# Message pass of the relational layer: how far ahead the vector engine builds the scaled one-hots, and where the scalar engine copies the transposed node window

A Trainium2 kernel in raw Bass, reviewed for correctness before it was run.

## The reference

~~~python
import numpy as np
import jax
import jax.numpy as jnp
def _softmax(x, axis=-1):
    return jax.nn.softmax(x, axis=axis)
def _gelu(x):
    return jax.nn.gelu(x, approximate=True)
def _silu(x):
    return jax.nn.silu(x)
def _sigmoid(x):
    return jax.nn.sigmoid(x)
def _layernorm(x, axis=-1, eps=1e-05):
    m = jnp.mean(x, axis=axis, keepdims=True)
    v = jnp.var(x, axis=axis, keepdims=True)
    return (x - m) / jnp.sqrt(v + eps)
def _scatter_add(tgt, idx, src, axis=0):
    return tgt.at[idx].add(src)
def _segment_sum(src, seg, n):
    return jax.ops.segment_sum(src, seg, n)
kernel_name = 'mk_gnn_resnorm_d2_gnn_r8_94ab34'
def setup_inputs(seed: int=0):
    np.random.seed(seed)
    _w = jnp.asarray
    def _rec_inputs():
        import jax
        import jax.numpy as jnp
        _gk = jax.random.key(seed)
        x = -0.000202 + 1 * jax.random.normal(jax.random.fold_in(_gk, 1), (6250, 128), jnp.float32)
        src = jax.random.randint(jax.random.fold_in(_gk, 2), (100000,), 0, 6250, jnp.int32)
        dst = jnp.minimum((6250 * jax.random.uniform(jax.random.fold_in(_gk, 3), (100000,)) ** 2.0).astype(jnp.int32), 49999)
        _o = jnp.argsort(dst, stable=True)
        src = src[_o]
        dst = dst[_o]
        edge_type_32 = jax.random.randint(jax.random.fold_in(_gk, 12), (100000,), 0, 32, jnp.int32)
        edge_weight1 = jax.random.uniform(jax.random.fold_in(_gk, 13), (100000, 1), jnp.float32, 0.0, 0.999998)
        return (x, src, dst, edge_type_32, edge_weight1)
    x, src, dst, edge_type_32, edge_weight1 = _rec_inputs()
    def _L0_gnn_setup():
        import jax, jax.numpy as jnp
        import numpy as np
        N, E, D, F, R, B = (6250, 200000, 128, 128, 32, 8)
        key = jax.random.key(seed)
        ks = jax.random.split(key, 9)
        h = jax.random.normal(ks[0], (N, D), dtype=jnp.float32)
        src = jax.random.randint(ks[1], (E,), 0, N, dtype=jnp.int32)
        dst = jax.random.randint(ks[2], (E,), 0, N, dtype=jnp.int32)
        etype = jax.random.randint(ks[3], (E,), 0, R, dtype=jnp.int32)
        norm = jax.random.uniform(ks[4], (E, 1), dtype=jnp.float32)
        weight = jax.random.normal(ks[5], (B, D, F), dtype=jnp.float32) * (2.0 / (D + F)) ** 0.5
        w_comp = jax.random.normal(ks[6], (R, B), dtype=jnp.float32) * (2.0 / (R + B)) ** 0.5
        loop_weight = jax.random.normal(ks[7], (D, F), dtype=jnp.float32) * (2.0 / (D + F)) ** 0.5
        h_bias = jnp.zeros((F,), dtype=jnp.float32)
        return {'h': h, 'src': src, 'dst': dst, 'etype': etype, 'norm': norm, 'weight': weight, 'w_comp': w_comp, 'loop_weight': loop_weight, 'h_bias': h_bias}
    _L0_gnn_all = _L0_gnn_setup()
    _L0_gnn_in = {k: v for k, v in _L0_gnn_all.items() if k in ('weight', 'w_comp', 'loop_weight', 'h_bias')}
    del _L0_gnn_all
    def _L1_gnn_setup():
        import jax, jax.numpy as jnp
        import numpy as np
        N, E, C = (12500, 200000, 128)
        EPS = 1e-05
        def _bn(x, g, b):
            mu = jnp.mean(x, axis=0)
            var = jnp.mean((x - mu) ** 2, axis=0)
            return g * (x - mu) * jax.lax.rsqrt(var + EPS) + b
        key = jax.random.key(seed)
        ks = jax.random.split(key, 8)
        s = 1.0 / np.sqrt(C)
        return {'h': jax.random.normal(ks[0], (N, C), jnp.float32), 'src': jax.random.randint(ks[1], (E,), 0, N, jnp.int32), 'dst': jax.random.randint(ks[2], (E,), 0, N, jnp.int32), 'theta_w': jax.random.normal(ks[3], (C, C), jnp.float32) * s, 'phi_w': jax.random.normal(ks[4], (C, C), jnp.float32) * s, 'fc1_w': jax.random.normal(ks[5], (C, C), jnp.float32) * s, 'bn0_g': jnp.ones((C,), jnp.float32), 'bn0_b': jnp.zeros((C,), jnp.float32), 'bn1_g': jnp.ones((C,), jnp.float32), 'bn1_b': jnp.zeros((C,), jnp.float32)}
    _L1_gnn_all = _L1_gnn_setup()
    _L1_gnn_in = {k: v for k, v in _L1_gnn_all.items() if k in ('theta_w', 'phi_w', 'fc1_w', 'bn0_g', 'bn0_b', 'bn1_g', 'bn1_b')}
    del _L1_gnn_all
    return {'x': x, 'src': src, 'dst': dst, 'edge_type_32': edge_type_32, 'edge_weight1': edge_weight1, 'L0_gnn_weight': _L0_gnn_in['weight'], 'L0_gnn_w_comp': _L0_gnn_in['w_comp'], 'L0_gnn_loop_weight': _L0_gnn_in['loop_weight'], 'L0_gnn_h_bias': _L0_gnn_in['h_bias'], 'L1_gnn_theta_w': _L1_gnn_in['theta_w'], 'L1_gnn_phi_w': _L1_gnn_in['phi_w'], 'L1_gnn_fc1_w': _L1_gnn_in['fc1_w'], 'L1_gnn_bn0_g': _L1_gnn_in['bn0_g'], 'L1_gnn_bn0_b': _L1_gnn_in['bn0_b'], 'L1_gnn_bn1_g': _L1_gnn_in['bn1_g'], 'L1_gnn_bn1_b': _L1_gnn_in['bn1_b']}
def reference(x, src, dst, edge_type_32, edge_weight1, L0_gnn_weight, L0_gnn_w_comp, L0_gnn_loop_weight, L0_gnn_h_bias, L1_gnn_theta_w, L1_gnn_phi_w, L1_gnn_fc1_w, L1_gnn_bn0_g, L1_gnn_bn0_b, L1_gnn_bn1_g, L1_gnn_bn1_b):
    import jax
    import jax.numpy as jnp
    def _L0_gnn_ref(h, src, dst, etype, norm, weight, w_comp, loop_weight, h_bias):
        import jax, jax.numpy as jnp
        import numpy as np
        N, E, D, F, R, B = (6250, 200000, 128, 128, 32, 8)
        n_nodes, d_in = h.shape
        n_rels = w_comp.shape[0]
        W_rel = jnp.einsum('rb,bdf->rdf', w_comp, weight)
        seg = etype * n_nodes + dst
        agg = jax.ops.segment_sum(h[src] * norm, seg, num_segments=n_rels * n_nodes)
        agg = agg.reshape(n_rels, n_nodes, d_in)
        node_repr = jnp.einsum('rnd,rdf->nf', agg, W_rel)
        node_repr = node_repr + h_bias + h @ loop_weight
        return jax.nn.relu(node_repr)
    def _L1_gnn_ref(h, src, dst, theta_w, phi_w, fc1_w, bn0_g, bn0_b, bn1_g, bn1_b):
        import jax, jax.numpy as jnp
        import numpy as np
        N, E, C = (12500, 200000, 128)
        EPS = 1e-05
        def _bn(x, g, b):
            mu = jnp.mean(x, axis=0)
            var = jnp.mean((x - mu) ** 2, axis=0)
            return g * (x - mu) * jax.lax.rsqrt(var + EPS) + b
        n = h.shape[0]
        x_src = h[src]
        x_dst = h[dst]
        e = (x_dst - x_src) @ theta_w.T + x_src @ phi_w.T
        e = jax.nn.relu(_bn(e, bn0_g, bn0_b))
        e = e @ fc1_w.T
        e = jax.nn.relu(_bn(e, bn1_g, bn1_b))
        agg = jax.ops.segment_sum(e, dst, num_segments=n)
        cnt = jax.ops.segment_sum(jnp.ones((e.shape[0],), e.dtype), dst, num_segments=n)
        x = agg / jnp.maximum(cnt, 1.0)[:, None]
        return jax.nn.relu(x + h)
    x = _layernorm(x + _L0_gnn_ref(x, src, dst, edge_type_32, edge_weight1, L0_gnn_weight, L0_gnn_w_comp, L0_gnn_loop_weight, L0_gnn_h_bias), axis=-1)
    x = _layernorm(x + _L1_gnn_ref(x, src, dst, L1_gnn_theta_w, L1_gnn_phi_w, L1_gnn_fc1_w, L1_gnn_bn0_g, L1_gnn_bn0_b, L1_gnn_bn1_g, L1_gnn_bn1_b), axis=-1)
    return x
_drawn_inputs = setup_inputs
def setup_inputs(seed=0):
    import zlib
    import numpy as np
    out = dict(_drawn_inputs(seed))
    spreads = {'L0_gnn_h_bias': (0.0, 0.1),
     'L1_gnn_bn0_g': (1.0, 0.537),
     'L1_gnn_bn0_b': (0.0, 0.635),
     'L1_gnn_bn1_g': (1.0, 0.2),
     'L1_gnn_bn1_b': (0.0, 0.331)}
    factors = {}
    for name, (base, spread) in spreads.items():
        noise = np.random.default_rng([zlib.crc32(name.encode()), seed]).standard_normal(out[name].shape)
        drawn = base * np.exp(spread * noise) if base else spread * noise
        out[name] = jnp.asarray(drawn.astype(out[name].dtype))
    for name, factor in factors.items():
        out[name] = (out[name] * factor).astype(out[name].dtype)
    return out
~~~

## The kernel before

This version passed the check below.

Parts that the change does not touch are left out, as marked.

~~~python
from contextlib import ExitStack
import concourse.bass as bass
from concourse import mybir
P = 128
F32 = mybir.dt.float32
BF16 = mybir.dt.bfloat16
I32 = mybir.dt.int32
ALU = mybir.AluOpType
ACT = mybir.ActivationFunctionType
AX = mybir.AxisListType
EPS = 1e-5
D = 128
TILE = 128
TPC = 4
CHUNK = TILE * TPC
CPG = 4
TPG = TPC * CPG
GROUP = CHUNK * CPG
TNODES = 128
TNODES_BITS = 7
WIN = 80
TWIN = 24
WPB = 4
NK = P // TPC
SPAN = 1 << 13
# ... lines 26 to 35 left out
def gnn_kernel(nc, x, src, dst, etype, norm, weight, w_comp, loop_w, h_bias,
               theta, phi, fc1, g0, b0, g1, b1, out):
    N = x.shape[0]
    E = src.shape[0]
    R, B = w_comp.shape
    NW = (N + TNODES - 1) // TNODES
    NXW = (N + WIN - 1) // WIN
    NTW = (N + TWIN - 1) // TWIN
    LASTN = N - (NW - 1) * TNODES
    NBU = (NW + WPB - 1) // WPB
    NWP = NBU * WPB
    NG = (E + GROUP - 1) // GROUP
    NCH = NG * CPG
    NB = (NG * TPG + P - 1) // P
    FULLB = E // (P * TILE)
    LROWS = E // TILE - FULLB * P
    LEDGE = E % TILE
    LASTC = E - (NCH - 1) * CHUNK
    ZW = B * TWIN
    EB = NB * TILE
    EVEN, ODD = NG - NG // 2, NG // 2
    assert NG % 2 == 1 and NBU % 2 == 1 and NW % 2 == 1
    assert 0 < LASTC <= CHUNK and FULLB == NB - 1 and LEDGE and NW > (NBU - 1) * WPB
    assert TPC * R == P and NW == NG
    ctx = ExitStack()
    def sb(name, shape, dt=F32):
        return ctx.enter_context(nc.sbuf_tensor(name, shape, dt))
    def sem(name):
        return ctx.enter_context(nc.semaphore(name))
    with ctx:
        atab = nc.dram_tensor("atab", [NWP * TNODES, 3 * D], BF16, kind="Internal").ap()
        btab = nc.dram_tensor("btab", [NWP * TNODES, D], F32, kind="Internal").ap()
        digits_d = nc.dram_tensor("digits_d", [2, NB * P * TILE], BF16, kind="Internal").ap()
        bounds_d = nc.dram_tensor("bounds_d", [NB, NK], I32, kind="Internal").ap()
        pairs_d = nc.dram_tensor("pairs_d", [NB, P // 2], I32, kind="Internal").ap()
        reaches_d = nc.dram_tensor("reaches_d", [NB, P], I32, kind="Internal").ap()
        wide_d = nc.dram_tensor("wide_d", [NB, P // TPG], I32, kind="Internal").ap()
        spill = nc.dram_tensor("spill", [NG, P, GROUP], F32, kind="Internal").ap()
        X = sb("X", [P, NWP, D])
        ACC = sb("ACC", [P, NWP * TNODES])
# ... lines 76 to 96 left out
        G = sb("G", [P, 2, TPG, D])
# ... lines 98 to 119 left out
        xn = sb("xn", [P, 2, WPB * D])
        xT = sb("xT", [P, 2, WPB * D])
        bst = sb("bst", [P, 2, WPB * D])
        resid = sb("resid", [P, WPB * D])
        BIG_N = 14 * 1024
        BIG = sb("BIG", [P, BIG_N])
# ... lines 126 to 169 left out
        c_win = part(NK)[0:NB, :].bitcast(I32)
        c_tile, e_min, e_ext = (xT[0:NB, 0, P * k:P * (k + 1)] for k in range(3))
        e_int = xn[0:NB, 0, 0:2 * P].bitcast(I32)
        e_reach = xn[0:NB, 0, 2 * P:3 * P].bitcast(I32)
        e_wide = xn[0:NB, 0, 3 * P:3 * P + P // TPG].bitcast(I32)
        e_pair = xn[0:NB, 1, 0:P // 2].bitcast(mybir.dt.int16)
        PS = ctx.enter_context(nc.psum_tensor("PS", [P, 8, 512], F32))
# ... lines 177 to 211 left out
        xwin_ready = sem("xwin_ready")
        xwT_ps = sem("xwT_ps")
        xwT_ready = sem("xwT_ready")
        loop_ps = sem("loop_ps")
        loop_done = sem("loop_done")
# ... lines 217 to 299 left out
        def first_use(use):
            return isinstance(use, int) and use == 0
        def last(i, n):
            return isinstance(i, int) and i == n - 1
        def after(g, h, use, k):
            if k + 1 < CPG:
                return g, h, use, k + 1
# ... lines 307 to 330 left out
        def _(sp):
# ... lines 332 to 377 left out
            def load_windows(g, h, use):
                for k in range(CPG):
                    if k == CPG // 2 and not last(g, NG):
                        load_digits(g + 1, 1 - h)
                    reach = reach_of(sp, CPG * g + k)
# ... lines 383 to 465 left out
        def _(pe):
# ... lines 467 to 526 left out
            def add_messages(g, h, use):
                for k in range(CPG):
                    nxt = after(g, h, use, k)
                    if nxt:
                        scaled_sums(*nxt)
                    take(pe, z_copied)
                    take(pe, seg_free)
# ... lines 534 to 537 left out
                    if k == 0:
                        take(pe, xwin_ready)
                        take(pe, loop_done)
                        pe.transpose(PS[:, 7, 0:P], xn[:, h, 0:D], ident[:, :]).then_inc(xwT_ps, 1)
                    if k == 2:
                        take(pe, xwT_ready)
                        pe.matmul(PS[:, 7, P:2 * P], loop_s[:, :], xT[:, h, 0:D], start=True, stop=True).then_inc(loop_ps, 1)
                def tile(j, reach):
                    def further(i):
# ... lines 547 to 556 left out
            def turn_sums(u, s, use):
                take(pe, accw_ready)
                take(pe, accw_used)
                for w in range(WPB):
                    mm = pe.transpose(PS[:, s, w * D:(w + 1) * D], xT[:, s, w * D:(w + 1) * D], ident[:, :])
                mm.then_inc(sums_turned, 1)
            by_pairs(pe, NBU, turn_sums)
            def node_tables(u, s, use):
# ... lines 565 to 569 left out
                for half, bank, free, full in ((0, 4 + s, a_split, a_ps), (1, 6 + s, b_copied, b_ps)):
                    take(pe, free)
                    for w in range(WPB):
                        mm = pe.matmul(PS[:, bank, w * D:(w + 1) * D], xT[:, s, w * D:(w + 1) * D],
                                       thph[:, half * D:(half + 1) * D], start=(w == 0), stop=(w == WPB - 1), skip_group_check=True)
                    mm.then_inc(full, 1)
# ... lines 576 to 582 left out
            def edge_features(g, h, use):
                for k in range(CPG):
# ... lines 585 to 587 left out
                    for q in range(TPC):
                        pe.matmul(PS[:, 2 + k % 2, q * TILE:(q + 1) * TILE], G[:, h, TPC * k + q, :], ident[:, :],
                                  start=(q == 0), stop=False, skip_group_check=True)
                    nxt = after(g, h, use, k)
                    if nxt:
                        spread_dst(*nxt)
                    reached(pe, "pe", aw_in[k], 16 * (g + 1))
                    take(pe, ohT_ready)
# ... lines 596 to 600 left out
                    for q in range(TPC):
                        mm = pe.matmul(PS[:, 7, 0:NW], oh_lo[:, k % 2, q, :], oh_hi[:, k % 2, q, :],
                                       start=(isinstance(g, int) and g == 0 and k == 0 and q == 0),
                                       stop=(last(g, NG) and k == CPG - 1 and q == TPC - 1), skip_group_check=True)
                    mm.then_inc(cnt_done, 1)
                    def further(i):
# ... lines 607 to 609 left out
                            mm = pe.matmul(PS[:, 2 + k % 2, :], awx[0:WIN, a, :], ohTx[0:WIN, :],
                                           start=False, stop=(a == 2), skip_group_check=True)
                        mm.then_inc(lookx_done, 1)
                    further_windows(pe, reach, further)
            spread_dst(0, 0, 0, 0)
            by_pairs(pe, NG, edge_features)
            def second_product(g, h, use):
                take(pe, hot_ready)
                pe.sem_inc(st_free, 1)
                for k in range(CPG):
                    take(pe, e2_free)
                    pe.matmul(PS[:, CPG * h + k, :], fc1T[:, :], hot[:, h, k * CHUNK:(k + 1) * CHUNK],
                              start=True, stop=True).then_inc(e2_ready, 1)
            by_pairs(pe, NG, second_product)
            take(pe, fc1_scaled)
            pe.transpose(PS[:, 0, 0:D], diag[:, :], ident[:, :])
            pe.matmul(PS[:, 1, 0:D], ones[:, :], diag_t[:, :], start=True, stop=True).then_inc(fc1s_ps, 1)
            pe.wait_ge(pass3_go, 1)
            def second_again(g, h, use, k):
                take(pe, hot_ready)
                if k == CPG - 1:
                    pe.sem_inc(st_free, 1)
                pe.matmul(PS[:, k, :], onesb[0:96, :], shift3[:, :, :].rearrange("p q d -> p (q d)"),
                          start=True, stop=False, skip_group_check=True)
                for q in range(TPC):
                    t = TPC * k + q
                    mm = pe.matmul(PS[:, k, q * D:(q + 1) * D], hot[:, h, t * TILE:(t + 1) * TILE], fc1sT[:, :],
                                   start=False, stop=(q == TPC - 1), skip_group_check=True)
                mm.then_inc(y_ready, 1)
            def sum_edges(g, h, use):
                for k in range(CPG):
                    nxt = (g, h, use, k)
                    for _ in range(3):
                        nxt = nxt and after(*nxt)
                    if nxt:
                        second_again(*nxt)
                    take(pe, r2_ready)
                    take(pe, seg_free)
                    take(pe, oh_ready)
                    for q in range(TPC):
                        mm = pe.matmul(PS[:, 4 + k % 2, 0:WIN], R2[:, k, q, :], oh3[:, k, q, :],
                                       start=(q == 0), stop=(q == TPC - 1))
                    mm.then_inc(seg_ready, 1)
                    def further(i):
                        take(pe, ohx_ready)
                        for q in range(TPC):
                            mm = pe.matmul(PS[:, 6, 0:WIN], R2[:, k, q, :], ohx[:, q, :],
                                           start=(q == 0), stop=(q == TPC - 1))
                        mm.then_inc(segx_ready, 1)
                    further_windows(pe, reach_of(pe, CPG * g + k), further)
            second_again(0, 0, 0, 0)
            second_again(0, 0, 0, 1)
            second_again(0, 0, 0, 2)
            by_pairs(pe, NG, sum_edges)
            by_pairs(pe, NBU, turn_sums)
        @block.scalar
        def _(act):
            act.wait_ge(const_done, 9)
            act.wait_ge(edges_in["src"], 48)
            act.activation(f_src, r_src, ACT.Copy).then_inc(src_rows, 1)
            def columns(k, to):
                act.wait_ge(rows_T, k + 1)
                at_b = 2 + 2 * (k % 3)
                act.activation(to[:, :], flat(PS[:, at_b:at_b + 2, :])[:, 0:NB * P], ACT.Copy).then_inc(cols_ready, 1)
            columns(0, srcT)
            act.wait_ge(cols_ready, 1)
            for h in range(2):
                take(act, ix_free)
                act.activation(ix[:, h, :], srcT[:, h * TPG:(h + 1) * TPG], ACT.Copy).then_inc(ix_ready, 1)
            act.wait_ge(edges_in["typ"], 48)
            act.activation(typ_b, r_typ, ACT.Copy).then_inc(typ_rows, 1)
            for k, to in enumerate((dst0T, normT, dstT, hiT, loT)):
                columns(k + 1, to)
            act.sem_inc(sel_free, 2)
            def select_tiles(c, s):
                take(act, sel_free)
                act.activation(sel[:, s, :].rearrange("p (q r) -> p q r", r=R), each(identb[:, bass.ds(c * TPC, TPC)], R),
                               ACT.Copy).then_inc(sel_ready, 1)
            act.wait_ge(coef_consts, 1)
            with act.Fori(0, NK // 2) as i:
                select_tiles(2 * i, 0)
                select_tiles(2 * i + 1, 1)
            act.wait_ge(x_in, 32)
            def add_messages(g, h, use):
                for k in range(CPG):
                    if k == 0:
                        act.activation(xn[:, h, 0:D], win(X, g), ACT.Copy).then_inc(xwin_ready, 1)
                    take(act, z_ready)
                    act.activation(zs[:, k % 2, :, :, :].rearrange("p (a q) k n -> p a (q k n)", a=2),
                                   PS[:, 2 * (k % 2):2 * (k % 2) + 2, 0:2 * ZW], ACT.Copy).then_inc(z_copied, 1)
                    if k == 0:
                        take(act, xwT_ps)
                        act.activation(xT[:, h, 0:D], PS[:, 7, 0:P], ACT.Copy).then_inc(xwT_ready, 1)
                    if k == 1 and not (isinstance(g, int) and g in (0, NG - 1)):
                        take(act, ix_free)
                        act.activation(ix[:, 1 - h, :], srcT[:, bass.ds((g + 1) * TPG, TPG)], ACT.Copy).then_inc(ix_ready, 1)
            by_pairs(act, NG, add_messages)
            def turned_sums(bias):
                def copy_sums(u, s, use):
                    if not first_use(use):
                        take(act, accw_ps)
                    act.activation(xT[:, s, :], ACC[:, bass.ds(u * (WPB * TNODES), WPB * TNODES)], ACT.Identity,
                                   bias=bias).then_inc(accw_ready, 1)
                by_pairs(act, NBU, copy_sums)
                take(act, accw_ps, 2)
            act.wait_ge(wts_in, 16 * 10)
            take(act, sums_done)
            turned_sums(bn_in[:, 4:5])
            take(act, var_ready)
            act.activation(ln_r[:, :], ln_mv[:, :, 1], ACT.Sqrt).then_inc(sd_ready, 1)
            def copy_b(u, s, use):
                take(act, nT_ps)
                act.activation(xT[:, s, :], PS[:, 2 + s, :], ACT.Copy).then_inc(nT_ready, 1)
                take(act, b_ps)
                if not first_use(use):
                    reached(act, "act", bst_out[s], 16 * use)
                act.activation(bst[:, s, :], PS[:, 6 + s, :], ACT.Copy).then_inc(act_self, 1)
                take(act, act_self)
                act.sem_inc(bst_ready, 1)
                act.sem_inc(b_copied, 1)
            act.sem_inc(b_copied, 2)
            by_pairs(act, NBU, copy_b)
            for h in range(2):
                take(act, ix_free)
                act.activation(ix[:, h, :], srcT[:, h * TPG:(h + 1) * TPG], ACT.Copy).then_inc(ix_ready, 1)
            act.sem_inc(e_free, 2)
            def store_e(g, h, use):
                if not first_use(use):
                    reached(act, "act", stored[h], 16 * use)
                    take(act, e_measured)
                for k in range(CPG):
                    take(act, e_ready)
                    act.activation(stage[:, h, k * CHUNK:(k + 1) * CHUNK], PS[:, 2 + k % 2, :],
                                   ACT.Copy).then_inc(act_self, 1)
                    take(act, act_self)
                    act.sem_inc(e_free, 1)
                    act.sem_inc(e_copied, 1)
                act.dma_start(spill[bass.ds(g, 1), :, :].rearrange("o p n -> (o p) n"), stage[:, h, :]).then_inc(stored[h], 16)
                if not isinstance(g, int) or g + 2 < NG:
                    take(act, ix_free)
                    act.activation(ix[:, h, :], srcT[:, bass.ds((g + 2) * TPG, TPG)], ACT.Copy).then_inc(ix_ready, 1)
            store_e(0, 0, 0)
            store_e(1, 1, 0)
            with act.Fori(1, NG // 2 - 1) as i:
                store_e(2 * i, 0, i)
                store_e(2 * i + 1, 1, i)
            for g in range(NG - 3, NG):
                store_e(g, g % 2, g // 2)
            take(act, e_measured, 2)
            act.sem_inc(st_free, 2)
            act.sem_inc(hot_free, 2)
            def deviation(at):
                take(act, bn_var)
                act.activation(small[:, at + 3:at + 4], small[:, at + 2:at + 3], ACT.Sqrt).then_inc(bn_sd, 1)
            deviation(0)
            act.wait_ge(bn0_ready, 1)
            def relu_e(g, h, use):
                reached(act, "act", st_in[h], 16 * (use + 1))
                take(act, hot_free)
                act.activation(hot[:, h, :], stage[:, h, :], ACT.Relu, bias=small[:, 6:7],
                               scale=small[:, 5:6]).then_inc(hot_ready, 1)
            by_pairs(act, NG, relu_e)
            deviation(8)
            act.wait_ge(pass3_go, 1)
            def relu_e_again(g, h, use, k):
                if k == 0:
                    reached(act, "act", st_in[h], 16 * (use + 1 + (EVEN, ODD)[h]))
                c = slice(k * CHUNK, (k + 1) * CHUNK)
                act.activation(hot[:, h, c], stage[:, h, c], ACT.Relu, bias=small[:, 6:7],
                               scale=small[:, 5:6]).then_inc(hot_ready, 1)
            def relu_e2(g, h, use):
                for k in range(CPG):
                    if not last(g, NG):
                        relu_e_again(g + 1, 1 - h, use + h, k)
                    take(act, y_ready)
                    take(act, r2_free)
                    act.activation(R2[:, k, :, :].rearrange("p q d -> p (q d)"), PS[:, k, :],
                                   ACT.Relu).then_inc(r2_ready, 1)
            for k in range(CPG):
                relu_e_again(0, 0, 0, k)
            by_pairs(act, NG, relu_e2)
            turned_sums(0.0)
            take(act, var_ready)
            act.activation(ln_r[:, :], ln_mv[:, :, 1], ACT.Sqrt).then_inc(sd_ready, 1)
        @block.vector
        def _(dve):
            def step(ins):
# ... lines 797 to 820 left out
            step(dve.tensor_copy(c_ext[:, 0:NK], c_max))
            assert WIN == 16 * 5 and N <= 16 * 1023
            step(dve.tensor_scalar(c_ext[:, NK:2 * NK], c_ext[:, 0:NK], 4, None, ALU.arith_shift_right))
            step(dve.tensor_scalar(c_ext[:, 0:NK], c_ext[:, NK:2 * NK], 205.0, None, ALU.mult))
# ... lines 825 to 832 left out
            dve.sem_inc(rel_rows, 1)
            assert TWIN == 8 * 3 and N <= 8 * 1023
            step(dve.tensor_scalar(e_min, PS[0:NB, 0, 0:P], float(N - 1), None, ALU.min))
            step(dve.tensor_tensor(e_ext, PS[0:NB, 0, P:2 * P], e_min, ALU.subtract))
            step(dve.tensor_scalar(e_int[:, 0:P], e_ext, 0.0, None, ALU.max))
            step(dve.tensor_scalar(e_int[:, P:2 * P], e_int[:, 0:P], 3, None, ALU.arith_shift_right))
            step(dve.tensor_scalar(e_int[:, 0:P], e_int[:, P:2 * P], 683.0, None, ALU.mult))
            step(dve.tensor_scalar(e_int[:, P:2 * P], e_int[:, 0:P], 11, None, ALU.arith_shift_right))
            step(dve.tensor_copy(e_ext, e_int[:, P:2 * P]))
            step(dve.tensor_reduce(e_wide, e_ext.rearrange("b (g t) -> b g t", t=TPG), AX.X, ALU.max))
            step(dve.tensor_copy(e_pair, e_min))
            step(dve.tensor_scalar(e_min, e_min, float(SPAN), None, ALU.add))
            step(dve.scalar_tensor_tensor(out=e_reach, in0=e_ext, scalar=float(SPAN), in1=e_min, op0=ALU.mult, op1=ALU.add))
            dve.sem_inc(setup_out, 1)
            step(dve.tensor_copy(i_rel, f_rel))
            step(dve.tensor_scalar(i_hi, i_rel, TNODES_BITS, None, ALU.arith_shift_right))
            dve.tensor_scalar(dig_hi, i_hi, float(TNODES), None, ALU.mult)
            step(dve.scalar_tensor_tensor(out=dig_lo, in0=i_hi, scalar=-float(TNODES), in1=i_rel, op0=ALU.mult, op1=ALU.add))
            dve.sem_inc(setup_out, 1)
            step(dve.tensor_scalar(a_hi, r_dst, TNODES_BITS, None, ALU.arith_shift_right))
            step(dve.tensor_copy(f_hi, a_hi))
            dve.sem_inc(hi_rows, 1)
            step(dve.scalar_tensor_tensor(out=f_lo, in0=f_hi, scalar=-float(TNODES), in1=f_dst, op0=ALU.mult, op1=ALU.add))
            dve.sem_inc(lo_rows, 1)
            dve.wait_ge(wcomp_in, 16 * TPC)
            for a in range(3):
                step(dve.tensor_copy(wbd_p[:, a, :], wbd if a == 0 else wbd_r))
                if a < 2:
                    step(dve.tensor_tensor(wbd_r, wbd if a == 0 else wbd_r, wbd_p[:, a, :], ALU.subtract))
            dve.sem_inc(coef_consts, 1)
            dve.wait_ge(wT_ps, 1)
            step(dve.tensor_copy(thph[:, 0:D], PS[:, 6, 0:D]))
            step(dve.tensor_copy(fc1T[:, :], PS[:, 6, 2 * D:3 * D]))
            step(dve.tensor_tensor(thph[:, D:2 * D], PS[:, 6, D:2 * D], thph[:, 0:D], ALU.subtract))
            dve.wait_ge(cols_ready, 6)
            dve.wait_ge(typ_rows, 1)
            step(dve.memset(X[:, NW - 1:NWP, :], 0.0))
            dve.sem_inc(rows_used, 1)
            dve.sem_inc(wT_done, 1)
            step(dve.memset(ACC[:, :], 0.0))
            dve.sem_inc(coef_free, 2)
            def one_hot_types(s):
                take(dve, typ_ps)
                dve.sem_inc(sel_free, 1)
                dve.tensor_scalar(rel_oh[:, s, :], flat(PS[:, 2 * s:2 * s + 2, :])[:, 0:NB * TILE], rel_col[:, :], None,
                                  ALU.is_equal).then_inc(rel_oh_ready, 1)
            def scale_coef(c, s):
                tiles = bass.ds(c * TPC, TPC)
                nrm = normT[:, :].rearrange("p (b t o) -> p b t o", b=NB, o=1)[:, :, tiles, :].to_broadcast([P, NB, TPC, B])
                take(dve, coef_ps)
                dve.tensor_tensor(coef[:, :, tiles, :],
                                  PS[:, 4 + s, 0:NB * TPC * B].rearrange("p (b q k) -> p b q k", b=NB, q=TPC),
                                  nrm, ALU.mult).then_inc(coef_free, 1)
            one_hot_types(0)
            with dve.Fori(0, NK // 2 - 1) as i:
                one_hot_types(1)
                scale_coef(2 * i, 0)
                one_hot_types(0)
                scale_coef(2 * i + 1, 1)
            one_hot_types(1)
            scale_coef(NK - 2, 0)
            scale_coef(NK - 1, 1)
            dve.drain().then_inc(dve_self, 1)
            take(dve, dve_self)
            dve.wait_ge(bnd_in, 64)
            def add_sums(g, k, bank):
                reach = reach_of(dve, CPG * g + k)
                base = least_dst(dve, reach)
                acc = ACC[:, bass.ds(base, WIN)]
                take(dve, added)
                dve.sem_inc(seg_free, 1)
                take(dve, seg_ready)
                dve.tensor_tensor(acc, acc, PS[:, bank + k % 2, 0:WIN], ALU.add).then_inc(added, 1)
                def further(i):
                    for q in range(TPC):
                        t = TPG * g + TPC * k + q
                        step(dve.tensor_scalar(ohx[:, q, :], iota_w[:, 0:WIN], win_off[:, bass.ds(i, 1)],
                                               dstT[:, bass.ds(t, 1)], ALU.add, ALU.is_equal))
                    dve.sem_inc(ohx_ready, 1)
                    take(dve, segx_ready)
                    accx = ACC[:, bass.ds(nc.s_assert_within(base + i * WIN, 0, N - 1, skip_runtime_bounds_check_because="no window starts past the greatest dst"), WIN)]
                    take(dve, added)
                    dve.tensor_tensor(accx, accx, PS[:, bank + 2, 0:WIN], ALU.add).then_inc(added, 1)
                further_windows(dve, reach, further)
            coefs = coef.rearrange("p b t k -> p (b t k)")
            def scaled_hots(g, k):
                for q in range(TPC):
                    t = TPG * g + TPC * k + q
                    ins = dve.scalar_tensor_tensor(out=soh[:, k % 2, q, :, :], in0=over(iota_w[:, 0:TWIN], B, TWIN),
                                                   scalar=dst0T[:, bass.ds(t, 1)], in1=each(coefs[:, bass.ds(t * B, B)], TWIN),
                                                   op0=ALU.is_equal, op1=ALU.mult)
                ins.then_inc(oh_ready, 1)
            def add_messages(g, h, use):
                for k in range(CPG):
                    nxt = after(g, h, use, k)
                    if nxt:
                        scaled_hots(nxt[0], nxt[3])
                    firsts = [b for q in range(0, TPC, 2) for b in pair_of(dve, TPG * g + TPC * k + q)]
                    accs = [ACC[:, bass.ds(b, TWIN)] for b in firsts]
                    for q in range(TPC):
                        take(dve, added)
                        if q == 0:
                            dve.sem_inc(seg_free, 1)
                            take(dve, seg_ready)
                        dve.tensor_tensor(accs[q], accs[q], PS[:, 4 + k % 2, q * TWIN:(q + 1) * TWIN], ALU.add).then_inc(added, 1)
                acc = ACC[:, bass.ds(g * TNODES, TNODES)]
                take(dve, loop_ps)
                take(dve, added)
                dve.tensor_tensor(acc, acc, PS[:, 7, P:2 * P], ALU.add).then_inc(added, 1)
                take(dve, added)
                dve.sem_inc(added, 1)
                dve.sem_inc(loop_done, 1)
                def tile(j, reach):
                    t = TPG * g + j
                    step(dve.tensor_copy(gx, G[:, h, bass.ds(j, 1), :].rearrange("p o d -> p (o d)")))
                    def further(i):
                        step(dve.tensor_scalar(ohx[:, 0, 0:TWIN], iota_w[:, 0:TWIN], win_off0[:, bass.ds(i, 1)],
                                               dst0T[:, bass.ds(t, 1)], ALU.add, ALU.is_equal))
                        step(dve.tensor_tensor(sohx, over(ohx[:, 0, 0:TWIN], B, TWIN), each(coefs[:, bass.ds(t * B, B)], TWIN), ALU.mult))
                        dve.sem_inc(ohx_ready, 1)
                        take(dve, zx_ready)
                        step(dve.tensor_copy(zsx.rearrange("p k n -> p (k n)"), PS[:, 6, 0:ZW]))
                        dve.sem_inc(zx_copied, 1)
                        take(dve, segx_ready)
                        accx = ACC[:, bass.ds(nc.s_assert_within(reach % SPAN + i * TWIN, 0, N - 1, skip_runtime_bounds_check_because="no window starts past the greatest dst"), TWIN)]
                        step(dve.tensor_tensor(accx, accx, PS[:, 6, ZW:ZW + TWIN], ALU.add))
                    further_windows(dve, reach, further)
                tile_windows(dve, g, tile)
                dve.sem_inc(g_free, CPG)
                dve.sem_inc(ix_free, 1)
            dve.sem_inc(seg_free, 1)
            dve.sem_inc(added, 1)
            dve.sem_inc(loop_done, 1)
            scaled_hots(0, 0)
            by_pairs(dve, NG, add_messages)
            take(dve, added)
            take(dve, seg_free)
            dve.sem_inc(sums_done, 1)
            def moments(u):
                for w in range(WPB):
                    dve.bn_stats(win(ln_st, u * WPB + w), win(X, u * WPB + w))
            def layer_norm_stats():
                dve.drain()
                m0, m1, v0, v1 = ln_st[:, :, 1], ln_st[:, :, 4], ln_st[:, :, 2], ln_st[:, :, 5]
                step(dve.tensor_tensor(ln_mv[:, :, 0], m0, m1, ALU.add))
                step(dve.tensor_scalar(ln_mv[:, :, 0], ln_mv[:, :, 0], 0.5, None, ALU.mult))
                step(dve.tensor_tensor(ln_mv[:, :, 1], m0, m1, ALU.subtract))
                step(dve.tensor_scalar(ln_mv[:, :, 1], ln_mv[:, :, 1], 0.5, None, ALU.mult))
                step(dve.tensor_tensor(ln_mv[:, :, 1], ln_mv[:, :, 1], ln_mv[:, :, 1], ALU.mult))
                step(dve.tensor_tensor(ln_r[:, :], v0, v1, ALU.add))
                step(dve.scalar_tensor_tensor(out=ln_mv[:, :, 1], in0=ln_r[:, :], scalar=1.0 / D, in1=ln_mv[:, :, 1],
                                              op0=ALU.mult, op1=ALU.add))
                step(dve.tensor_scalar(ln_mv[:, :, 1], ln_mv[:, :, 1], EPS, None, ALU.add))
                dve.sem_inc(var_ready, 1)
                take(dve, sd_ready)
                step(dve.reciprocal(ln_r[:, :], ln_r[:, :]))
            def normalise(u, s):
                for w in range(WPB):
                    v = u * WPB + w
                    ins = dve.tensor_scalar(xn[:, s, w * D:(w + 1) * D], win(X, v), ln_mv[:, bass.ds(v, 1), 0],
                                            ln_r[:, bass.ds(v, 1)], ALU.subtract, ALU.mult)
                return ins
            dve.sem_inc(accw_used, 2)
            def residual0(u, s, use):
                take(dve, sums_turned)
                dve.sem_inc(accw_ps, 1)
                xb = flat(X[:, bass.ds(u * WPB, WPB), :])
                step(dve.scalar_tensor_tensor(out=xb, in0=PS[:, s, :], scalar=0.0, in1=xb, op0=ALU.max, op1=ALU.add))
                dve.sem_inc(accw_used, 1)
                moments(u)
            by_pairs(dve, NBU, residual0)
            layer_norm_stats()
            dve.sem_inc(a_split, 2)
            dve.sem_inc(xn_free, 2)
            def send_normal(u, s, use):
                take(dve, xn_free)
                step(normalise(u, s))
                dve.sem_inc(xn_kept, 1)
                dve.sem_inc(xn_ready, 1)
            def split_a(u, s, use):
                if not last(u, NBU):
                    send_normal(u + 1, 1 - s, use + s)
                take(dve, a_ps)
                if not first_use(use):
                    reached(dve, "dve", ast_out[s], 16 * use)
                ps = PS[:, 4 + s, :].rearrange("p (w d) -> p w d", w=WPB)
                res = resid[:, :].rearrange("p (w d) -> p w d", w=WPB)
                hi, mid, low = (ast[:, s, :, a, :] for a in range(3))
                step(dve.tensor_copy(hi, ps))
                step(dve.tensor_tensor(res, ps, hi, ALU.subtract))
                dve.sem_inc(a_split, 1)
                step(dve.tensor_copy(mid, res))
                step(dve.tensor_tensor(low, res, mid, ALU.subtract))
                dve.sem_inc(ast_ready, 1)
            send_normal(0, 0, 0)
            by_pairs(dve, NBU, split_a)
            take(dve, xn_free, 2)
            def count_hots(g, k):
                tiles = bass.ds(TPG * g + TPC * k, TPC)
                take(dve, cnt_done)
                dve.tensor_tensor(oh_lo[:, k % 2, :, :], over(iota_w[:, :], TPC, TNODES), each(loT[:, tiles], TNODES), ALU.is_equal)
                dve.tensor_tensor(oh_hi[:, k % 2, :, :], over(iota_h[:, :], TPC, NW), each(hiT[:, tiles], NW),
                                  ALU.is_equal).then_inc(cnt_oh, 1)
            dve.sem_inc(cnt_done, 2)
            dve.sem_inc(dig_free, 2)
            dve.sem_inc(d_free, 2)
            dve.sem_inc(aw_free, CPG)
            dve.sem_inc(awx_free, 1)
            def look_up(k):
                take(dve, d_ready)
                dve.tensor_scalar(ohT[0:WIN, k % 2, :], PS[0:WIN, k % 2, :], node_col[0:WIN, 0:1], None, ALU.is_equal).then_inc(ohT_ready, 1)
            def first_moments(g, h, k):
                c = CPG * g + k
                take(dve, e_copied)
                cols = LASTC if last(c, NCH) else CHUNK
                dve.bn_stats(win(stats, c), stage[:, h, k * CHUNK:k * CHUNK + cols])
            def edge_features(g, h, use):
                for k in range(CPG):
                    nxt = after(g, h, use, k)
                    if nxt:
                        look_up(nxt[3])
                        count_hots(nxt[0], nxt[3])
                    reach = reach_of(dve, CPG * g + k)
                    take(dve, look_done)
                    def further(i):
# ... lines 1058 to 1149 left out
_INS = ['x', 'src', 'dst', 'edge_type_32', 'edge_weight1', 'L0_gnn_weight', 'L0_gnn_w_comp', 'L0_gnn_loop_weight',
        'L0_gnn_h_bias', 'L1_gnn_theta_w', 'L1_gnn_phi_w', 'L1_gnn_fc1_w', 'L1_gnn_bn0_g', 'L1_gnn_bn0_b',
        'L1_gnn_bn1_g', 'L1_gnn_bn1_b']
def kernel(**inputs):
# ... lines 1154 to 1158 left out
    for name in _INS:
        a = np.ascontiguousarray(inputs[name])
        arrays[f"in_{name}"] = a
        args.append(nc.dram_tensor(f"in_{name}", a.shape, mybir.dt.from_np(a.dtype), kind="ExternalInput").ap())
    out = nc.dram_tensor("out_0", inputs["x"].shape, F32, kind="ExternalOutput").ap()
# ... lines 1164 to 1166 left out
~~~

## The change

The change takes two pieces of work off the critical path of `add_messages`. The vector engine now builds the scaled one-hots two chunks ahead of the chunk whose sums it adds, with chunks 0 and 1 built before the loop, so the tensor engine finds its right-hand operand ready. The scalar engine copies the transposed node window to `xT` in trip 1 instead of trip 0, after the index copy. The self-loop product needs that window only in trip 2, so the copy no longer delays the scalar engine's next `z` copy.

~~~diff
--- before.py
+++ after.py
@@ -696,14 +696,14 @@
                         act.activation(xn[:, h, 0:D], win(X, g), ACT.Copy).then_inc(xwin_ready, 1)
                     take(act, z_ready)
                     act.activation(zs[:, k % 2, :, :, :].rearrange("p (a q) k n -> p a (q k n)", a=2),
                                    PS[:, 2 * (k % 2):2 * (k % 2) + 2, 0:2 * ZW], ACT.Copy).then_inc(z_copied, 1)
-                    if k == 0:
-                        take(act, xwT_ps)
-                        act.activation(xT[:, h, 0:D], PS[:, 7, 0:P], ACT.Copy).then_inc(xwT_ready, 1)
                     if k == 1 and not (isinstance(g, int) and g in (0, NG - 1)):
                         take(act, ix_free)
                         act.activation(ix[:, 1 - h, :], srcT[:, bass.ds((g + 1) * TPG, TPG)], ACT.Copy).then_inc(ix_ready, 1)
+                    if k == 1:
+                        take(act, xwT_ps)
+                        act.activation(xT[:, h, 0:D], PS[:, 7, 0:P], ACT.Copy).then_inc(xwT_ready, 1)
             by_pairs(act, NG, add_messages)
             def turned_sums(bias):
                 def copy_sums(u, s, use):
                     if not first_use(use):
@@ -924,8 +924,9 @@
                 ins.then_inc(oh_ready, 1)
             def add_messages(g, h, use):
                 for k in range(CPG):
                     nxt = after(g, h, use, k)
+                    nxt = nxt and after(*nxt)
                     if nxt:
                         scaled_hots(nxt[0], nxt[3])
                     firsts = [b for q in range(0, TPC, 2) for b in pair_of(dve, TPG * g + TPC * k + q)]
                     accs = [ACC[:, bass.ds(b, TWIN)] for b in firsts]
@@ -963,8 +964,9 @@
             dve.sem_inc(seg_free, 1)
             dve.sem_inc(added, 1)
             dve.sem_inc(loop_done, 1)
             scaled_hots(0, 0)
+            scaled_hots(0, 1)
             by_pairs(dve, NG, add_messages)
             take(dve, added)
             take(dve, seg_free)
             dve.sem_inc(sums_done, 1)
~~~

## The check

The check is the build for the chip, then a run in the instruction-level simulator with its race detector on. The run must end, and the outputs must be finite and agree with the reference within bounds. The ways it can end:

A. it passes
B. a data race: two accesses to the same memory (SBUF, PSUM or DRAM) that nothing orders, a PSUM bank conflict among them
C. a semaphore race: a wait that different increments can meet, or an increment or clear that is not ordered with a wait and can change what the wait sees
D. deadlock or hang: instructions wait on each other for ever, whether the build finds the cycle, the simulator stops, or the run times out
E. NaN or inf turns up in an output or on the way
F. wrong values: finite, but they differ from the reference by more than the check allows
G. a read of memory that was never written or still holds another tile's data, or an access out of bounds
H. the build refuses the kernel: no space, an operand or instruction that the hardware rules do not allow, or a check of the builder such as low-precision accumulation
I. the chip stops the program with an error

## The review, before the run

**`soh`, two slots, written by the vector engine and read by the tensor engine.**
`scaled_hots(g, k)` writes `soh[:, k % 2, q, :, :]` and contains no wait. It only signals `oh_ready`. The reader is `scaled_sums`, whose body is left out; its products are what `z_ready` announces. The writer's only protection is what the vector engine has already waited for when it reaches the call.

Before the change, trip k wrote chunk k+1 into the slot of chunk k-1. The vector engine had taken `seg_ready` of chunk k-1 in the previous trip. The tensor engine raises that only after `take(pe, z_copied)` for chunk k-1, so the old reads were finished.

After the change, trip k writes chunk k+2 into the slot of chunk k. The reads to outlast are those of `scaled_sums(k)`. In tensor-engine trip k-1, `scaled_sums(*nxt)` for chunk k precedes the matmuls that raise `seg_ready` for k-1. Matmuls finish in program order (the Trainium skill, "TensorE: Matmul & The Clock Gate"). So the wait of trip k-1 covers the overwrite in trip k, for every k ≥ 1 and across group borders.

The first trip has no trip before it. The vector engine runs `scaled_hots(0, 0)` into slot 0 and `scaled_hots(0, 1)` into slot 1. It then enters `add_messages(0, ...)` with k = 0, where `nxt = nxt and after(*nxt)` gives chunk 2. `scaled_hots(0, 2)` writes slot 0 at once. The first `take(dve, added)` and `take(dve, seg_ready)` come later in that trip. Nothing orders this write after the tensor engine's reads of chunk 0.

The tensor engine starts those reads once `oh_ready` reaches 1. They may be running, finished or not yet started when chunk 2 arrives. If they have not started, chunk 0 is multiplied with chunk 2's one-hots. This place deserves the least trust, and no visible line closes it.

**`oh_ready` counts.** There are two increments ahead of the loop and one per trip except the last two, which makes NG·CPG as before. Its value can now reach 3 at the start. Counting ahead is already used elsewhere, as with `hot_ready` before `relu_e2`. The count does not protect the slot, since no semaphore returns a free slot to the writer.

**Indices.** Two steps of `after` cross at most one group border because CPG is 4. At the last group, k = 2 yields nothing and k = 3 short-circuits. Safe.

**`xT` and bank 7.** The tensor engine writes `PS[:, 7, 0:P]` in trip 0, and the scalar engine now reads it in trip 1 after `take(act, xwT_ps)`. The next write to bank 7 is the loop product in trip 2, after `take(pe, xwT_ready)`. The next group's transpose waits for `loop_done`. `xT[:, h]` was last read two groups earlier, and several `z_ready` waits lie between. Safe.

**Deadlock.** The scalar engine's trip 1 needs `z_ready` of chunk 1 and `xwT_ps`, both issued in tensor-engine trip 0. The copy now also follows `take(act, ix_free)`, which the vector engine grants at the end of group g-1. That grant depends on nothing in group g's trip 1. Tensor-engine trip 2 waits for `z_copied` of chunk 2, which already lay behind the index copy. There is no new cycle.

**`xn`.** The slot is reused after two groups, and the scalar engine has by then taken `xwT_ps` for the earlier transpose. Safe.

**Numerics and build.** There are no new dtypes, shapes or allocations, and the arithmetic is the same.

If the detector credited the tensor engine's wait with all three increments, the first sign would be wrong sums. An overwrite during or after the reads is a plain unordered write after read.

A 4%, B 86%, C 3%, D 1%, E 0.5%, F 4.5%, G 0.5%, H 0.4%, I 0.1%

Forecast: B

## The result

The version failed with a data race.

~~~text
RaceCondition: Single-core race (core 0)
WRITE(BIG) without proper synchronization with prior op WRITE(BIG) which is DVE instruction #116, but this WRITE is only synchronized with DVE instructions through #115.
Prior Instruction I-6439 : DVE TensorScalarPtr out=[dt.float32@BIG_set+7168:[[14336, 128], [1, 192]]] in=[dt.float32@iota_w_set:[[128, 128], [0, 8], [1, 24]], dt.float32@dst0T_set:[[896, 128], [1, 1]], dt.float32@BIG_set:[[14336, 128], [1, 8], [0, 24]]] op0=AluOpType.is_equal reverse0=False op1=AluOpType.mult reverse1=False apply_transpose=False is_tensor_scalar_addr=False is_scalar_tensor_tensor=True is_tensor_tensor_scan=False negate_second_output=False 
Current Instruction I-6447 : DVE TensorScalarPtr out=[dt.float32@BIG_set+7168:[[14336, 128], [1, 192]]] in=[dt.float32@iota_w_set:[[128, 128], [0, 8], [1, 24]], dt.float32@dst0T_set+8:[[896, 128], [1, 1]], dt.float32@BIG_set+64:[[14336, 128], [1, 8], [0, 24]]] op0=AluOpType.is_equal reverse0=False op1=AluOpType.mult reverse1=False apply_transpose=False is_tensor_scalar_addr=False is_scalar_tensor_tensor=True is_tensor_tensor_scan=False negate_second_output=False 
~~~

## The repair

A later version passed the same check. Against the failing version:

~~~diff
--- before.py
+++ after.py
@@ -918,30 +918,30 @@
             def scaled_hots(g, k):
                 for q in range(TPC):
                     t = TPG * g + TPC * k + q
                     ins = dve.scalar_tensor_tensor(out=soh[:, k % 2, q, :, :], in0=over(iota_w[:, 0:TWIN], B, TWIN),
                                                    scalar=dst0T[:, bass.ds(t, 1)], in1=each(coefs[:, bass.ds(t * B, B)], TWIN),
                                                    op0=ALU.is_equal, op1=ALU.mult)
                 ins.then_inc(oh_ready, 1)
             def add_messages(g, h, use):
                 for k in range(CPG):
-                    nxt = after(g, h, use, k)
-                    nxt = nxt and after(*nxt)
-                    if nxt:
-                        scaled_hots(nxt[0], nxt[3])
                     firsts = [b for q in range(0, TPC, 2) for b in pair_of(dve, TPG * g + TPC * k + q)]
                     accs = [ACC[:, bass.ds(b, TWIN)] for b in firsts]
                     for q in range(TPC):
                         take(dve, added)
                         if q == 0:
                             dve.sem_inc(seg_free, 1)
                             take(dve, seg_ready)
                         dve.tensor_tensor(accs[q], accs[q], PS[:, 4 + k % 2, q * TWIN:(q + 1) * TWIN], ALU.add).then_inc(added, 1)
+                    nxt = after(g, h, use, k)
+                    nxt = nxt and after(*nxt)
+                    if nxt:
+                        scaled_hots(nxt[0], nxt[3])
                 acc = ACC[:, bass.ds(g * TNODES, TNODES)]
                 take(dve, loop_ps)
                 take(dve, added)
                 dve.tensor_tensor(acc, acc, PS[:, 7, P:2 * P], ALU.add).then_inc(added, 1)
                 take(dve, added)
                 dve.sem_inc(added, 1)
                 dve.sem_inc(loop_done, 1)
                 def tile(j, reach):
                     t = TPG * g + j
~~~

## Which parts matter

Each of these was run through the same check:

- only the part of the repair at lines 927 to 930 (from `nxt = after(g, h, use, k)`) of the failing version: deadlocked ("DeadlockException: Deadlock detected! / simulate(): machine quiescent with 5 timeline(s) still parked — deadlock: /   core 0 I-1344: parked on SemWait { wait: SyncWait { sync_type: semaphore, id: 148, ant_name: Some("ix_ready"), wait_mode: sem_ge_imm, wait_value: Some(1), wait_reg: None }, receive_overhead_ns: 8 }")
- only the part of the repair at lines 939 to 939 (from `acc = ACC[:, bass.ds(g * TNODES, TNODES)]`) of the failing version: failed with a data race, as before

## Why

**The overwrite.** `scaled_hots(g, k)` writes `soh[:, k % 2, q, :, :]`, so two slots serve every chunk. It contains no wait; it only signals `oh_ready`.

The change builds two chunks before the loop, `scaled_hots(0, 0)` and `scaled_hots(0, 1)`, which fills both slots. Trip 0 of `add_messages` then steps `after` twice. It calls `scaled_hots` for chunk 2 at the top of the trip, before any `take`. Chunk 2 has `k % 2` equal to 0, which is chunk 0's slot.

**Reading the message.** I-6439 reads `dst0T_set` at offset 0 and coefficients at `BIG_set` offset 0, so its tile is t = 0, the first of chunk 0. I-6447 reads `dst0T_set+8` and `BIG_set+64`. With 8 coefficients per tile that is t = 8, the first tile of chunk 2, because TPC is 4.

Both write `BIG_set+7168` over 192 elements, which is 8 × 24. The numbers differ by 8, the four instructions of chunk 0 plus the four of chunk 1. Chunk 2 therefore follows chunk 1 directly.

The last wait shown by which the vector engine learns of its own finished work is `take(dve, dve_self)` after the drain. That lies before the first `scaled_hots`, and "only synchronized with DVE instructions through #115" fits it. The checker named the write-after-write on the vector engine. The tensor engine's reads of chunk 0 are equally unordered with the new write, but no message shown names that pair.

**Why the earlier version was ordered.** There, trip k wrote chunk k+1 into the slot of chunk k-1. The previous trip had already taken `seg_ready` for chunk k-1. That signal follows the tensor engine's use of the chunk, and so also the writes that fed it.

**The repair.** The block moves behind the four adds of the same trip. Chunk k+2 is now written after `take(dve, seg_ready)` for chunk k, the chunk that owned the slot. In the tensor engine's order, `scaled_sums` for chunk k stands ahead of the sums that raise `seg_ready` for chunk k. This is real ordering, so it cures the fault and does not merely silence the checker. The depth of two and both calls before the loop remain.

**The partial runs.** Adding only the later block leaves the unguarded early call, and the race stays.

Deleting only the early block leaves two `oh_ready` increments in this pass, for chunks 0 and 1, and the run deadlocks. In the tensor engine's trip 1, `scaled_sums` for chunk 2 stands before `take(pe, z_copied)` and `take(pe, seg_free)`. Its wait on `oh_ready` is inferred, because its body is left out. The tensor engine stops there, before the sums of chunk 1. The vector engine, in its trip 1, then waits at `take(dve, seg_ready)` for chunk 1 and never reaches `dve.sem_inc(ix_free, 1)` at the end of the group.

The scalar engine waits in trip 2 for `z_ready` of chunk 2. The next index copies belong to later groups, behind that wait. The parked `ix_ready` wait is therefore downstream; its own code is not shown.

Both halves of the move are needed.

**Unrelated.** The scalar engine's move of the `xT` copy to trip 1 stays unchanged in the passing version.

**Not settled.** No run tests whether later trips of the failing version were ordered. The `seg_ready` wait of trip k-1 may have covered them, since `scaled_sums` for chunk k precedes that signal in the tensor engine's code.

## On a chip

The fault could do harm on a chip: the engines are ordered only by semaphores, as the Trainium skill says in "Trainium Architecture — The Big Picture", so chunk 2's one-hots could replace chunk 0's before or while the tensor engine reads them, and chunk 0's sums would be wrong with no error. The reported pair alone, two writes by one engine with seven others between them, is less likely to do harm, because VectorE's queue is strict FIFO ("PSUM — Partial Sum Buffer"). How often the overwrite would win on a chip is not shown.

## The review in hindsight

The letter and the place were right. The deciding step was to treat the first trip apart from the rest: "The first trip has no trip before it." It followed `scaled_hots(0, 0)`, `scaled_hots(0, 1)` and the doubled `after` to chunk 2 landing in slot 0, and noted that the first `take` comes later in the trip. It also saw that the `oh_ready` count says nothing about whether a slot is free.

One gap remains. The review considered only the tensor engine: "Nothing orders this write after the tensor engine's reads of chunk 0." The checker reported the vector engine's write of chunk 2 against its own write of chunk 0. The same missing wait leaves that pair unordered. It can be seen in the code, since no `take` stands between the two calls before the loop and the third call.

The argument that trips k ≥ 1 are covered was tested by no run.

## What to carry to other kernels

When a producer is moved further ahead, compare the new distance with the number of slots. At a distance of two over two slots, the write must stand behind a wait that proves the slot's present content was consumed. Trace the calls before the loop and the first trip separately, because a wait inherited from an earlier trip does not exist there. Include the producer's own earlier write in the list of pairs, since the race detector asks for order between two writes of the vector engine as well.
